# A change to a kernel

A Trainium2 kernel in raw Bass for eight cores. Each change is traced through the code before it is run; then its result is given, and at the end why.

## The inputs

From the reference program:

~~~python
kernel_name = 'mk_seq_preln_d1_jaxref_4096_63f434'
def setup_inputs(seed: int = 0):
    np.random.seed(seed)
    _w = jnp.asarray
    def _L0_attn_setup():
        import jax, jax.numpy as jnp
        import numpy as np
        HIDDEN = 4096
        NHQ = 32
        NHKV = 8
        HEAD_DIM = HIDDEN // NHQ
        THETA = 10000.0
        def _rope(x, theta_base):
            b, h, s, d = x.shape
            inv_freq = 1.0 / theta_base ** (jnp.arange(0, d, 2, dtype=jnp.float32)[:d // 2] / d)
            freqs = jnp.arange(s, dtype=jnp.float32)[:, None] * inv_freq[None, :]
            cos = jnp.cos(freqs).astype(x.dtype)
            sin = jnp.sin(freqs).astype(x.dtype)
            x1, x2 = (x[..., :d // 2], x[..., d // 2:])
            return jnp.concatenate([x1 * cos - x2 * sin, x2 * cos + x1 * sin], axis=-1)
        key = jax.random.key(seed)
        ks = jax.random.split(key, 5)
        std = 1.0 / np.sqrt(HIDDEN)
        x = jax.random.normal(ks[0], (2, 2048, HIDDEN), dtype=jnp.float32)
        Wq = jax.random.normal(ks[1], (HIDDEN, HIDDEN), dtype=jnp.float32) * std
        Wk = jax.random.normal(ks[2], (HIDDEN, NHKV * HEAD_DIM), dtype=jnp.float32) * std
        Wv = jax.random.normal(ks[3], (HIDDEN, NHKV * HEAD_DIM), dtype=jnp.float32) * std
        Wo = jax.random.normal(ks[4], (HIDDEN, HIDDEN), dtype=jnp.float32) * std
        return {'x': x, 'Wq': Wq, 'Wk': Wk, 'Wv': Wv, 'Wo': Wo}
    _L0_attn_in = _L0_attn_setup()
    def _L0_ffn_setup():
        import jax, jax.numpy as jnp
        import numpy as np
        LORA_R = 16
        SCALE = 16.0 / np.sqrt(16.0)
        NUM_EXPERTS = 4
        TOP_K = 2
        IN_F = 4096
        OUT_F = 4096
        key = jax.random.key(seed)
        k_x, k_a, k_b, k_r = jax.random.split(key, 4)
        x = jax.random.normal(k_x, (2, 2048, IN_F), dtype=jnp.float32)
        A = jax.random.normal(k_a, (NUM_EXPERTS, LORA_R, IN_F), dtype=jnp.float32) * (1.0 / np.sqrt(IN_F))
        B = jax.random.normal(k_b, (NUM_EXPERTS, OUT_F, LORA_R), dtype=jnp.float32) * 0.02
        Wr = jax.random.normal(k_r, (NUM_EXPERTS, IN_F), dtype=jnp.float32) * 0.02
        return {'x': x, 'A': A, 'B': B, 'Wr': Wr}
    _L0_ffn_in = _L0_ffn_setup()
    _d = {
        "L0_attn_x": _L0_attn_in["x"],
        "L0_attn_Wq": _L0_attn_in["Wq"],
        "L0_attn_Wk": _L0_attn_in["Wk"],
        "L0_attn_Wv": _L0_attn_in["Wv"],
        "L0_attn_Wo": _L0_attn_in["Wo"],
        "L0_ffn_A": _L0_ffn_in["A"],
        "L0_ffn_B": _L0_ffn_in["B"],
        "L0_ffn_Wr": _L0_ffn_in["Wr"],
    }
    _x0 = _d["L0_attn_x"]
    _d["L0_attn_x"] = jax.random.normal(jax.random.fold_in(jax.random.key(seed), 1), (8, 2048, 4096), dtype=_x0.dtype)
    del _x0
    return _d
~~~

## The kernel

This version passes the check below. Parts that the changes do not touch are left out, as marked.

~~~python
import numpy as np
import ml_dtypes
import concourse.bass as bass
import concourse.mybir as mybir
from concourse.bass_utils import run_bass_kernel_spmd
BFNP = ml_dtypes.bfloat16
F32 = mybir.dt.float32
F32R = mybir.dt.float32r
BF16 = mybir.dt.bfloat16
AX = mybir.AxisListType.X
OP = mybir.AluOpType
AF = mybir.ActivationFunctionType
NEG_SHIFT = -16.0
EPS = 1e-5
D = 4096
S = 2048
NCH = D // 128
NKV = 8
NG = 4
NT = S // 128
NE = 4
R = 16
ER = NE * R
EW = ER + NE + 1
SCL = float(1.0 / np.sqrt(128.0))
GQ = (1, 2, 3, 0)
TILES = tuple(4 * g + jl for g in range(NG) for jl in (3, 2, 1, 0))
STEPS = [(tp, j, i) for tp, j in enumerate(TILES) for i in range(j + 1)]
NSTEP = len(STEPS)
ENDS = [sum(j + 1 for j in TILES[:tp + 1]) - 1 for tp in range(NT)]
ONES_AT = {ENDS[tp] + 3: tp for tp in range(NT)}
OUT_AT = {ENDS[tp] + 5: tp for tp in range(NT)}
NTICK = NSTEP + 5
def stage_units(k):
    q = [(k, "Q", h, g) for h in range(4) for g in GQ]
    if k == 0:
        return [(k, c, 0, g) for g in range(NG) for c in "KV"] + q
    return q + [(k, c, 0, g) for c in "KV" for g in range(NG)]
UNITS = [u for k in range(NKV) for u in stage_units(k)]
NU = len(UNITS)
UNIT_NO = {u: n for n, u in enumerate(UNITS)}
ROPED = [u for u in UNITS if u[1] != "V"]
ROPE_NO = {u: n for n, u in enumerate(ROPED)}
HEADS = []
for u in UNITS:
    if u[:3] not in HEADS:
        HEADS.append(u[:3])
HEAD_NO = {hd: n for n, hd in enumerate(HEADS)}
FIRST_UNIT = {hd: min(n for n, u in enumerate(UNITS) if u[:3] == hd) for hd in HEADS}
FINAL_UNIT = {hd: max(n for n, u in enumerate(UNITS) if u[:3] == hd) for hd in HEADS}
NBLK = 4 * len(HEADS)
def ropes_ready(k, g):
    need = [(k, "K", 0, gg) for gg in range(g + 1)] + [(k, "Q", h, g) for h in range(4)]
    return max(ROPE_NO[u] for u in need) + 1
def adds_of(tp):
    return max(1, TILES[tp])
ADDS_THROUGH = [sum(adds_of(t) for t in range(tp + 1)) for tp in range(NT)]
ADDS_STAGE = ADDS_THROUGH[-1]
def adds_at(step):
    k, s = divmod(step, NSTEP)
    tp, j, i = STEPS[s]
    before = ADDS_THROUGH[tp] - adds_of(tp)
    return k * ADDS_STAGE + before + max(1, i)
def blk_slot(b):
    return b if b < 8 else (b - 8) % 7
def blk_fill(b):
    return sum(1 for x in range(b + 1) if blk_slot(x) == blk_slot(b))
def unit_ticks(n):
    k, pos = divmod(n, 24)
    if n < 24 or (n < NU and pos >= 16):
        return 0, 0, 0
    if n < NU:
        return k - 1, NTICK * pos // 16, NTICK * (pos + 1) // 16
    u = n - NU
    first = 0 if u == 0 else min(NTICK, 16 + 5 * (u - 1))
    return 7, first, min(NTICK, 16 + 5 * u)
def by_dve(n):
    return 2 + n % 2
def evacs_dve(n):
    return sum(by_dve(m) for m in range(n))
def evacs_act(n):
    return 4 * n - evacs_dve(n)
NH = 39
NW = 3
NOUT = 8
NPU = NG * 32
def deltas_in(u):
    g, j = divmod(u, 32)
    if g == 0 or j < 2 or j > 10:
        return range(0)
    a = 0 if j == 2 else 2 + 4 * (j - 3)
    return range((g - 1) * 32 + a, (g - 1) * 32 + min(32, 2 + 4 * (j - 2)))
def build_program():
    nc = bass.Bass("TRN2", target_bir_lowering=False)
    x_d = nc.dram_tensor("x", [S, D], F32, kind="ExternalInput").ap()
    xt_d = nc.dram_tensor("xt", [NG, 32, 128, 512], F32, kind="ExternalInput").ap()
    wqkv_d = nc.dram_tensor("wqkv", [NKV, 6, 128, D], F32, kind="ExternalInput").ap()
    wo_d = nc.dram_tensor("wo", [32, 128, D], F32, kind="ExternalInput").ap()
    awr_d = nc.dram_tensor("awr", [128, NCH * EW], F32, kind="ExternalInput").ap()
    bcat_d = nc.dram_tensor("bcat", [128, D // 2], F32, kind="ExternalInput").ap()
    cost_d = nc.dram_tensor("cost", [128, S], F32, kind="ExternalInput").ap()
    sint_d = nc.dram_tensor("sint", [128, S], F32, kind="ExternalInput").ap()
    iden_d = nc.dram_tensor("iden", [128, 128], BF16, kind="ExternalInput").ap()
    idenf_d = nc.dram_tensor("idenf", [EW, EW], F32, kind="ExternalInput").ap()
    tri_d = nc.dram_tensor("tri", [128, 128], BF16, kind="ExternalInput").ap()
    out_d = nc.dram_tensor("out", [NG, 32, 128, 512], F32, kind="ExternalOutput").ap()
    wos_d = nc.dram_tensor("wos", [32, 128, D], BF16, kind="Internal").ap()
    ao_d = nc.dram_tensor("aod", [NG, 128, 28 * 512], BF16, kind="Internal").ap()
    backing_h = nc.sbuf_tensor("backing", [128, 212800], mybir.dt.uint8).__enter__()
    base_addr = nc.lookup_mloc(backing_h).addr
    def at(name, cols, dtype, off):
        size = 2 if dtype == BF16 else 4
        assert off + cols * size <= 212800 and off % 4 == 0
        return nc.alloc_sbuf_tensor_at(name, [128, cols], dtype, offset=base_addr + off)
    XQ = 131072
    EO = XQ + 28672
    KO = EO + 4096
    TO = KO + 8192
    WR = TO + 16384
    ES = WR + 14336
    RC = ES + 4096
    TT = RC + 2048
    CO = TT + 2048
# ... lines 124 to 133 left out
    kt = at("kt", S, BF16, KO)
    vt = at("vt", S, BF16, KO + 4096)
    cost = at("cost_sb", S, F32, TO)
    sint = at("sint_sb", S, F32, TO + 8192)
# ... lines 138 to 140 left out
    rcp = [at(f"rcp{i}", 512, F32, ES + 2048 * i) for i in range(3)]
    tb = [at(f"t{i}", 512, BF16, TT + 1024 * i) for i in range(2)]
    onesf = at("onesf", 128, F32, TT)
    iden = at("iden_sb", 128, BF16, CO)
    tri = at("tri_sb", 128, BF16, CO + 256)
    onesr = at("onesr", 128, F32R, CO + 512)
# ... lines 147 to 157 left out
    h_off = ([28672, 30720] + [32768 + 2048 * i for i in range(16)]
             + [65536 + 8192 + 2048 * i for i in range(12)]
             + [3 * 32768 + 28672, 3 * 32768 + 30720] + [WR + 2048 * i for i in range(7)])
    h_free = ([UNIT_NO[(7, "V", 0, 0)]] * 2 + [UNIT_NO[(7, "V", 0, 1)]] * 16
              + [UNIT_NO[(7, "V", 0, 2)]] * 12 + [NU - 1] * 9)
    h = [at(f"h{i}", 512, F32, o) for i, o in enumerate(h_off)]
    wob = [at(f"wo{i}", D, BF16, o) for i, o in enumerate([TO, TO + 8192, 65536])]
    AQ = XQ + 4096
    awr = at("awr_sb", NCH * EW, BF16, AQ)
    shift = at("shift", 512, F32, AQ + 4416)
    ssq = at("ssq", 512, F32, AQ + 4416 + 2048)
    sq = at("sq", 512, F32, AQ + 4416 + 4096)
    dring = [at("d0", 512, BF16, AQ + 4416 + 6144), at("d1", 512, BF16, TT), at("d2", 512, BF16, TT + 1024)]
    csum = at("csum", EW, F32, AQ + 4416 + 7168)
    idenf = at("idenf_sb", EW, F32, AQ + 4416 + 7168 + 288)
    bcat = at("bcat_sb", D // 2, BF16, EO)
    midsb = at("midsb", 512, F32, KO)
    gcm = at("gcm", 272, F32, KO + 2048)
    gtmp = at("gtmp", 272, F32, KO + 3136)
    gmidT = at("gmidT", 512, BF16, KO + 4224)
    gmid = at("gmid", 256, BF16, KO + 5248)
    gsm = at("gsm", 128, F32, KO + 5760)
    bank = [nc.psum_tensor(f"bank{i}", [128, 512], F32).__enter__()[:, :] for i in range(8)]
    pbank, sbank, obank = bank[0:2], bank[2:4], bank[4:6]
    nbank, mbank = bank[6], bank[7]
    def obank_no(t):
        return (4, 5, 7)[t % NT % 3] if t < 7 * NT else 4 + t % 2
    def obank_of(t):
        return bank[obank_no(t)]
    def obank_before(t):
        return max([x for x in range(max(0, t - NT), t) if obank_no(x) == obank_no(t)], default=-1)
    lnbank = [b.bitcast(BF16) for b in bank[2:6]]
    mbank_bf = mbank.bitcast(BF16)
    dbank = bank[2:6]
    def sem(name):
        return nc.semaphore(name).__enter__()
    s_iden, s_tri, s_idf, s_xh = sem("iden_in"), sem("tri_in"), sem("idenf_in"), sem("x0_half_in")
    s_cos = [sem(f"cos{g}_in") for g in range(NG)]
    s_sin = [sem(f"sin{g}_in") for g in range(NG)]
    s_awr, s_bcat = sem("awr_in"), sem("bcat_in")
    s_x = [sem(f"x{i}_in") for i in range(4)]
    s_w = [sem(f"w{i}_in") for i in range(8)]
    s_conv = [sem(f"wo_kept{i}") for i in range(4)]
    s_aod = [sem(f"ao{g}_kept") for g in range(NG)]
    s_aol = [sem(f"ao{i}_in") for i in range(2)]
    s_wol = [sem(f"wo{i}_in") for i in range(NW)]
    s_xl = [sem(f"xt{i}_in") for i in range(NOUT)]
    s_out = [sem(f"out{i}_done") for i in range(NOUT)]
    s_cv, s_bn, s_ag, s_nm = sem("consts"), sem("bnstats"), sem("bnaggr"), sem("nmean_done")
    s_ln1, s_rs, s_xn = sem("lnvar"), sem("negmr_done"), sem("normed")
    s_tp, s_evd, s_eva = sem("tile_transposed"), sem("xnT_by_dve"), sem("xnT_by_act")
    s_prj, s_blk = sem("unit_done"), sem("block_used")
    s_rr, s_rope = sem("rope_products"), sem("rope_done")
    s_vT, s_vtp, s_ve = sem("vT_evac"), sem("v_transposed"), sem("v_evac")
    s_sc, s_ex, s_tri_v, s_pv, s_es = (sem("scores_done"), sem("exp_done"), sem("tri_done"),
                                       sem("pv_done"), sem("rowsum_add"))
    s_n, s_ln, s_rcp, s_ao = sem("rowsum_bcast"), sem("rowsum_ln"), sem("rowsum_rcp"), sem("ao_done")
    s_wo, s_h, s_hb = sem("wo_unit_done"), sem("resid_done"), sem("h0_cast")
    s_shm, s_sh, s_d = sem("shift_mm"), sem("shift_done"), sem("d_done")
    s_sq, s_ss = sem("square_done"), sem("square_sum")
    s_mid, s_me, s_st, s_cs, s_csd = (sem("mid_mm"), sem("mid_evac"), sem("token_stats"),
                                      sem("colsum_mm"), sem("colsum_evac"))
    s_gv, s_gr, s_gx, s_gt, s_gte = (sem("gate_ops"), sem("rstd2_done"), sem("gate_exp"),
                                     sem("gmidT_mm"), sem("gmidT_evac"))
    s_dl, s_la = sem("delta_mm"), sem("delta_add")
    def qhead(k, g, hh, p0=0, p1=128):
        return qslot[(k % 2, g)][p0:p1, hh * 512:(hh + 1) * 512]
    def qtile(k, g, jl):
        return qslot[(k % 2, g)][:, :].rearrange("p (h t) -> p h t", t=512)[
            :, :, jl * 128:(jl + 1) * 128]
    def heads4(ap):
        return ap.rearrange("p (h q) -> p h q", q=128)
    def xchunk(g, ci):
        if g == NG - 1:
            return xnT[:, g * NCH * 512:(g + 1) * NCH * 512].rearrange(
                "p (j c) -> p j c", j=4)[:, :, ci * 128:(ci + 1) * 128]
        return heads4(xnT[:, (g * NCH + ci) * 512:(g * NCH + ci + 1) * 512])
    def xnT_place(n, q):
        g, jl = divmod(n, 4)
        if g == NG - 1:
            c0 = g * NCH * 512 + jl * D + q * 1024
            return heads4(xnT[:, c0:c0 + 1024])
        return xnT[:, (g * NCH + q * 8) * 512:(g * NCH + q * 8 + 8) * 512].rearrange(
            "p (a t) -> p a t", t=512)[:, :, jl * 128:(jl + 1) * 128]
    def x_fill(n):
        return (n % 4, n // 4 + 1) if n < 12 else ((0, 4), (1, 4), (3, 4), (0, 5))[n - 12]
    def xs_half(n, half):
        if n == 14:
            return xsn[3][:, (4096 if half else 6144) + 0:(6144 if half else 8192)]
        return xsn[x_fill(n)[0]][:, half * 2048:(half + 1) * 2048]
    GATE_OPS = 18
    def tensor_program(e):
        def tile_transposes(n, q):
            src = xs_half(n, q // 2)
            e.wait_ge(s_xn, 2 * n + 2 if n == 14 else 2 * n + q // 2 + 1)
            if n and q < by_dve(n - 1):
                e.wait_ge(s_evd, evacs_dve(n - 1) + q + 1)
            elif n:
                e.wait_ge(s_eva, evacs_act(n - 1) + q - by_dve(n - 1) + 1)
            for c in range(8):
                m = nc.tensor.transpose(lnbank[q][:, c * 128:(c + 1) * 128],
                                        src[:, (q % 2 * 8 + c) * 128:(q % 2 * 8 + c + 1) * 128],
                                        iden[:, :])
            m.then_inc(s_tp, 1)
        def score(step):
            k, s = divmod(step, NSTEP)
            tp, j, i = STEPS[s]
            g, jl = divmod(j, 4)
            if tp % 4 == 0 and i == 0:
                e.wait_ge(s_rope, ropes_ready(k, g))
            if step >= 2:
                e.wait_ge(s_ex, step - 1)
            nc.tensor.matmul(heads4(sbank[step % 2]), kt[:, i * 128:(i + 1) * 128],
                             qtile(k, g, jl), start=True, stop=True).then_inc(s_sc, 1)
        def values(step):
            k, s = divmod(step, NSTEP)
            tp, j, i = STEPS[s]
            t = k * NT + tp
            if i == 0 and obank_before(t) >= 0:
                e.wait_ge(s_ao, obank_before(t) + 1)
            if i == 0 and tp == 2 and t < 7 * NT:
                e.wait_ge(s_ve, 4 * k + 4)
            if i == 0 and tp % 4 == 0:
                e.wait_ge(s_ve, k * 4 + j // 4 + 1)
            e.wait_ge(s_ex, step + 1)
            if i == j:
                e.wait_ge(s_tri_v, t + 1)
            nc.tensor.matmul(obank_of(t), vt[:, i * 128:(i + 1) * 128], ering[step % 4][:, :],
                             start=(i == 0), stop=(i == j)).then_inc(s_pv, 1)
        def row_sums(t):
            k, tp = divmod(t, NT)
            e.wait_ge(s_es, k * ADDS_STAGE + ADDS_THROUGH[tp])
            if t:
                e.wait_ge(s_ln, t)
            nc.tensor.matmul(nbank, onesr[:, :], esum[t % 3][:, :],
                             start=True, stop=True).then_inc(s_n, 1)
        def tick(k, s):
            if s < NSTEP:
                score(k * NSTEP + s)
            if s in ONES_AT:
                row_sums(k * NT + ONES_AT[s])
            if 3 <= s < NSTEP + 3:
                values(k * NSTEP + s - 3)
        def v_transposes(n):
            k, c, hh, g = UNITS[n]
            nv = k * 4 + g
            e.wait_ge(s_vT, nv + 1)
            if nv:
                e.wait_ge(s_ve, nv)
            if k and c == "V" and g == 0:
                e.wait_ge(s_ao, k * NT)
            for a in range(4):
                m = nc.tensor.transpose(mbank_bf[:, a * 128:(a + 1) * 128],
                                        tb[nv % 2][:, a * 128:(a + 1) * 128], iden[:, :])
            m.then_inc(s_vtp, 1)
        def tick_slots(n, span):
            k, a, b = unit_ticks(n)
            at_mm = {}
            for x in range(a, b):
                at_mm.setdefault((2 * (x - a) + 1) * span // (2 * (b - a)), []).append(x)
            return k, at_mm
        def bank_free(n):
            if n < 2:
                return
            u = UNITS[n - 2]
            if u[1] == "V":
                e.wait_ge(s_vT, u[0] * 4 + u[3] + 1)
            else:
                e.wait_ge(s_rr, 3 * (ROPE_NO[u] + 1))
        def delta_pair(d):
            g, j = divmod(d, 32)
            if d % 32 == 0:
                e.wait_ge(s_gte, g + 1)
            if d == 0:
                e.wait_ge(s_bcat, 16)
            if d >= 4:
                e.wait_ge(s_la, d - 2)
            block = slice((j // 2) * 128, (j // 2 + 1) * 128)
            nc.tensor.matmul(dbank[d % 4], bcat[0:64, block], gmidT[0:64, :],
                             start=True, stop=True).then_inc(s_dl, 1)
            nc.tensor.matmul(dbank[d % 4 + 1], bcat[64:128, block], gmidT[64:128, :],
                             start=True, stop=True).then_inc(s_dl, 1)
        def mid_product(u):
            g, j = divmod(u, 32)
            e.wait_ge(s_d, u + 1)
            if u == 0:
                e.wait_ge(s_awr, 16)
            nc.tensor.matmul(mbank[0:EW, :], awr[:, j * EW:(j + 1) * EW], dring[u % 3][:, :],
                             start=(j == 0), stop=(j == 31)).then_inc(s_mid, 1)
        def shift_product(g):
            e.wait_ge(s_hb, g + 1)
            if g == 0:
                e.wait_ge(s_ve, 4 * NKV)
            else:
                e.wait_ge(s_me, g)
            nc.tensor.matmul(mbank, onesb[:, :], dring[(g * 32) % 3][:, :],
                             start=True, stop=True).then_inc(s_shm, 1)
        def column_sums():
            e.wait_ge(s_ln, NKV * NT)
            for ci in range(NCH):
                m = nc.tensor.matmul(nbank[:, 0:EW], onesb[:, :], awr[:, ci * EW:(ci + 1) * EW],
                                     start=(ci == 0), stop=(ci == NCH - 1))
            m.then_inc(s_cs, 1)
        def token_stats(g):
            e.wait_ge(s_me, g + 1)
            e.wait_ge(s_ss, 31 * (g + 1))
            if g == 0:
                e.wait_ge(s_csd, 1)
                e.wait_ge(s_idf, 16)
            else:
                e.wait_ge(s_gv, GATE_OPS * g)
            for t in range(4):
                nc.tensor.transpose(nbank[:, t * EW:(t + 1) * EW],
                                    midsb[0:EW, t * 128:(t + 1) * 128], idenf[0:EW, 0:EW])
            for t in range(4):
                m = nc.tensor.matmul(nbank[:, 4 * EW + t:4 * EW + t + 1],
                                     ssq[:, t * 128:(t + 1) * 128], onec[:, 0:1],
                                     start=True, stop=True)
            m.then_inc(s_st, 1)
        def gmid_transposes(g):
            e.wait_ge(s_gv, GATE_OPS * (g + 1))
            if g == 0:
                e.wait_ge(s_ex, NKV * NSTEP)
            else:
                e.wait_ge(s_la, g * 32)
            for p0 in (0, 64):
                for t in range(4):
                    m = nc.tensor.matmul(dbank[3][p0:p0 + 64, t * 128:(t + 1) * 128],
                                         gmid[:, t * 64:(t + 1) * 64], iden[:, :],
                                         start=True, stop=True)
            m.then_inc(s_gt, 1)
        e.wait_ge(s_iden, 16)
# ... lines 390 to 392 left out
        for n, (k, c, hh, g) in enumerate(UNITS):
            hd = HEAD_NO[(k, c, hh)]
            first, final = n == FIRST_UNIT[(k, c, hh)], n == FINAL_UNIT[(k, c, hh)]
            ka, at_mm = tick_slots(n, 32)
            bank_free(n)
            if k == 0 and c == "K":
                e.wait_ge(s_evd, evacs_dve(4 * g + 4))
                e.wait_ge(s_eva, evacs_act(4 * g + 4))
            for ci in range(NCH):
                b = 4 * hd + ci // 8
                if first and ci % 8 == 0:
                    e.wait_ge(s_w[blk_slot(b)], 16 * blk_fill(b))
                m = nc.tensor.matmul(heads4(pbank[n % 2]),
                                     wblk[blk_slot(b)][:, (ci % 8) * 128:(ci % 8 + 1) * 128],
                                     xchunk(g, ci), start=(ci == 0), stop=(ci == NCH - 1))
                if ci == NCH - 1:
                    m.then_inc(s_prj, 1)
                elif final and ci % 8 == 7:
                    m.then_inc(s_blk, 1)
                for s in at_mm.get(ci, ()):
                    tick(ka, s)
                if ci % 4 == 3 and n < 6:
                    tile_transposes(4 + 2 * n + ci // 16, ci % 16 // 4)
                if ci == 15 and n and UNITS[n - 1][1] == "V":
                    v_transposes(n - 1)
        for u in range(NPU):
            g, j = divmod(u, 32)
            ka, at_mm = tick_slots(NU + u, 27 if u == 0 else 32)
            dl = list(deltas_in(u))
            if u >= 2:
                e.wait_ge(s_h, u - 1)
            else:
                bank_free(NU + u)
            if j == 0:
                e.wait_ge(s_aol[g % 2], 16 * (g // 2 + 1))
            e.wait_ge(s_wol[u % NW], 16 * (u // NW + 1))
            for ci in range(NCH):
                if j == 0 and ci == 28:
                    e.wait_ge(s_ao, 7 * NT + 4 * (g + 1))
                src = aoT[g % 2][:, ci * 512:(ci + 1) * 512] if ci < 28 else qhead(7, g, ci - 28)
                m = nc.tensor.matmul(pbank[u % 2], wob[u % NW][:, ci * 128:(ci + 1) * 128], src,
                                     start=(ci == 0), stop=(ci == NCH - 1))
                if ci == NCH - 1:
                    m.then_inc(s_wo, 1)
                for s in at_mm.get(ci, ()):
                    tick(ka, s)
                if u == 0 and ci == 15:
                    v_transposes(NU - 1)
                if ci == 13 and len(dl) == 4:
                    delta_pair(dl[0])
                if ci == 29 and len(dl):
                    delta_pair(dl[-2])
                if ci == 6 and j == 1 and g:
                    token_stats(g - 1)
                if ci == 8 and j == 2:
                    mid_product(u - 2)
                if ci == 12 and j == 2 and g:
                    gmid_transposes(g - 1)
                if ci == 16 and j == 1:
                    shift_product(g)
                if ci == 24 and u and j != 1:
                    mid_product(u - 1)
            if u == 31:
                column_sums()
        mid_product(NPU - 1)
        token_stats(NG - 1)
        gmid_transposes(NG - 1)
        for d in range(96, 128, 2):
            delta_pair(d)
    def scalar_program(e):
        def normalise(n, between):
# ... lines 464 to 472 left out
            e.wait_ge(s_nm, n + 1)
            nc.scalar.activation(negmr[p], nmean[p], AF.Identity, scale=rstd[p]).then_inc(s_rs, 1)
            e.wait_ge(s_rs, n + 1)
            a = 1 if n == 14 else 0
            nc.scalar.activation(xs_half(n, a), xs[b][:, a * 2048:(a + 1) * 2048], AF.Identity,
                                 bias=negmr[p], scale=rstd[p]).then_inc(s_xn, 1)
            between()
            e.wait_ge(s_xn, 2 * n + 1)
            nc.scalar.activation(xs_half(n, 1 - a), xs[b][:, (1 - a) * 2048:(2 - a) * 2048],
                                 AF.Identity, bias=negmr[p], scale=rstd[p]).then_inc(s_xn, 1)
        def evac_xnT(n):
            for q in range(by_dve(n), 4):
                e.wait_ge(s_tp, 4 * n + q + 1)
                nc.scalar.activation(xnT_place(n, q), heads4(lnbank[q]), AF.Identity).then_inc(s_eva, 1)
        def evac_vT(n):
            k, c, hh, g = UNITS[n]
            nv = k * 4 + g
            e.wait_ge(s_prj, n + 1)
            if k == 0:
                e.wait_ge(s_rope, ROPE_NO[(0, "K", 0, g)] + 1)
            else:
                e.wait_ge(s_rope, ROPE_NO[(k, "K", 0, NG - 1)] + 1)
            if nv >= 2:
                e.wait_ge(s_vtp, nv - 1)
            nc.scalar.activation(tb[nv % 2][:, :], pbank[n % 2], AF.Identity).then_inc(s_vT, 1)
        def evac_v(n):
            k, c, hh, g = UNITS[n]
            nv = k * 4 + g
            e.wait_ge(s_vtp, nv + 1)
            if k:
                e.wait_ge(s_pv, k * NSTEP)
            nc.scalar.activation(vt[:, g * 512:(g + 1) * 512], mbank_bf[:, 0:512],
                                 AF.Identity).then_inc(s_ve, 1)
        def exponentials(step):
            e.wait_ge(s_sc, step + 1)
            if step >= 4:
                e.wait_ge(s_pv, step - 3)
                e.wait_ge(s_es, adds_at(step - 4))
            nc.scalar.activation(ering[step % 4][:, :], sbank[step % 2], AF.Exp,
                                 bias=cvals[:, 3:4], scale=cvals[:, 2:3]).then_inc(s_ex, 1)
        def inverse_sums(t):
            e.wait_ge(s_n, t + 1)
            nc.scalar.activation(rcp[t % 3][:, :], nbank, AF.Ln).then_inc(s_ln, 1)
            e.wait_ge(s_ln, t + 1)
            nc.scalar.activation(rcp[t % 3][:, :], rcp[t % 3][:, :], AF.Exp, scale=-1.0).then_inc(s_rcp, 1)
        def tick(k, s):
            if s < NSTEP:
                exponentials(k * NSTEP + s)
            if s in ONES_AT:
                inverse_sums(k * NT + ONES_AT[s])
        def square(u):
            g, j = divmod(u, 32)
            e.wait_ge(s_d, u + 1)
            if j == 0:
                if g:
                    e.wait_ge(s_st, g)
                else:
                    e.wait_ge(s_aod[1], 16 * 7)
                nc.scalar.activation(ssq[:, :], dring[u % 3][:, :], AF.Square).then_inc(s_sq, 1)
                return
            if 31 * g + j - 1 >= 1:
                e.wait_ge(s_ss, 31 * g + j - 1)
            nc.scalar.activation(sq[:, :], dring[u % 3][:, :], AF.Square).then_inc(s_sq, 1)
        def evac_mid(g):
            e.wait_ge(s_mid, 32 * (g + 1))
            if g:
                e.wait_ge(s_st, g)
            nc.scalar.activation(midsb[0:EW, :], mbank[0:EW, :], AF.Identity).then_inc(s_me, 1)
        def gate_rows(g):
            e.wait_ge(s_gv, GATE_OPS * g + 4)
            nc.scalar.activation(gsm[:, 16:20], gsm[:, 12:16], AF.Ln,
                                 bias=cvals[:, 0:1]).then_inc(s_gr, 1)
            e.wait_ge(s_gr, 2 * g + 1)
            nc.scalar.activation(gsm[:, 20:24], gsm[:, 16:20], AF.Exp,
                                 scale=cvals[:, 1:2]).then_inc(s_gr, 1)
            e.wait_ge(s_gv, GATE_OPS * g + 13)
            nc.scalar.activation(gsm[:, 64:80], gsm[:, 48:64], AF.Exp).then_inc(s_gx, 1)
        def evac_gmidT(g):
            e.wait_ge(s_gt, g + 1)
            if g:
                e.wait_ge(s_dl, 32 * g)
            nc.scalar.activation(gmidT[:, :], dbank[3], AF.Identity).then_inc(s_gte, 1)
        e.wait_ge(s_cv, 8)
        nc.scalar.activation(small[:, 17:18], onec, AF.Ln)
        for n in range(NT):
            def between(n=n):
                if n:
                    evac_xnT(n - 1)
            normalise(n, between)
            if n in (8, 12):
                evac_vT(UNIT_NO[(0, "V", 0, (n - 8) // 4)])
            if n in (9, 13):
                evac_v(UNIT_NO[(0, "V", 0, (n - 9) // 4)])
        evac_xnT(NT - 1)
        evac_vT(UNIT_NO[(0, "V", 0, 2)])
        evac_v(UNIT_NO[(0, "V", 0, 2)])
        evac_vT(UNIT_NO[(0, "V", 0, 3)])
        for n in range(8, NU):
            k, a, b = unit_ticks(n)
            half = (a + b) // 2
            for s in range(a, half):
                tick(k, s)
            if UNITS[n - 1][1] == "V":
                evac_v(n - 1)
            for s in range(half, b):
                tick(k, s)
            if UNITS[n][1] == "V":
                evac_vT(n)
        for u in range(NPU):
            g, j = divmod(u, 32)
            k, a, b = unit_ticks(NU + u)
            early = (a + b) // 2 if u == 0 else min(b, a + 2)
            for s in range(a, early):
                tick(k, s)
            if u == 0:
                evac_v(NU - 1)
            if j == 2:
                square(u - 2)
            if u and j != 1:
                square(u - 1)
            for s in range(early, b):
                tick(k, s)
            if g and j == 0:
                evac_mid(g - 1)
            if g and j == 1:
                gate_rows(g - 1)
            if g and j == 2:
                evac_gmidT(g - 1)
        square(NPU - 1)
        evac_mid(NG - 1)
        gate_rows(NG - 1)
        evac_gmidT(NG - 1)
    def vector_program(e):
        def stats(n):
            p = n % 2
            b, fill = x_fill(n)
            if n:
                e.wait_ge(s_x[b], 16 * fill)
# ... lines 611 to 618 left out
            e.wait_ge(s_bn, 8 * (n + 1))
            if n >= 2:
                e.wait_ge(s_rs, n - 1)
            nc.vector.bn_aggr(agg[p], bst[:, :]).then_inc(s_ag, 1)
            e.wait_ge(s_ag, n + 1)
            nc.vector.tensor_scalar(nmean[p], agg[p][:, 0:1], -1.0, 0.0,
                                    OP.mult, OP.add).then_inc(s_nm, 1)
        def evac_xnT(n, q):
            e.wait_ge(s_tp, 4 * n + q + 1)
            nc.vector.tensor_copy(xnT_place(n, q), heads4(lnbank[q])).then_inc(s_evd, 1)
        def rope(n):
            k, c, hh, g = UNITS[n]
            no = ROPE_NO[UNITS[n]]
            p = pbank[n % 2]
            c0 = g * 512
            e.wait_ge(s_prj, n + 1)
            if k == 0 and c == "K":
                e.wait_ge(s_cos[g], 16)
                e.wait_ge(s_sin[g], 16)
            if no:
                e.wait_ge(s_rope, no)
            if k == 0 and c == "K" and g:
                e.wait_ge(s_vtp, g)
            elif (k == 0 and hh == 0 and g == GQ[0]) or (k and c == "Q" and hh == 0 and g == GQ[0]):
                e.wait_ge(s_vtp, 4 * k if k else 4)
            nc.vector.tensor_tensor(tb[0][:, :], p, cost[:, c0:c0 + 512], OP.mult).then_inc(s_rr, 1)
            nc.vector.tensor_tensor(tb[1][0:64, :], p[64:128, :], sint[64:128, c0:c0 + 512],
                                    OP.mult).then_inc(s_rr, 1)
            nc.vector.tensor_tensor(tb[1][64:128, :], p[0:64, :], sint[0:64, c0:c0 + 512],
                                    OP.mult).then_inc(s_rr, 1)
            if c == "K":
                dst = kt[:, c0:c0 + 512]
                if k:
                    e.wait_ge(s_sc, k * NSTEP)
            else:
                dst = qhead(k, g, hh)
                if g == 0 and k:
                    e.wait_ge(s_aod[0], 16 * k)
                elif g and k >= 2:
                    e.wait_ge(s_aod[g], 16 * (k - 1))
            e.wait_ge(s_rr, 3 * (no + 1))
            nc.vector.tensor_tensor(dst, tb[0][:, :], tb[1][:, :], OP.add).then_inc(s_rope, 1)
        def accumulate(step):
            k, s = divmod(step, NSTEP)
            tp, j, i = STEPS[s]
            t = k * NT + tp
            er = ering[step % 4]
            e.wait_ge(s_ex, step + 1)
# ... lines 667 to 673 left out
            if i <= 1 and t >= 3:
                e.wait_ge(s_ao, t - 2)
            if i == 0:
                nc.vector.tensor_copy(esum[t % 3][:, :], er[:, :]).then_inc(s_es, 1)
# ... lines 678 to 684 left out
        def attention_out(t):
            k, tp = divmod(t, NT)
            g, jl = divmod(TILES[tp], 4)
            e.wait_ge(s_rcp, t + 1)
            e.wait_ge(s_pv, k * NSTEP + ENDS[tp] + 1)
            nc.vector.tensor_tensor(qtile(k, g, jl), heads4(obank_of(t)), heads4(rcp[t % 3][:, :]),
                                    OP.mult).then_inc(s_ao, 1)
        def tick(k, s):
            if s in OUT_AT:
                attention_out(k * NT + OUT_AT[s])
            if s < NSTEP:
                accumulate(k * NSTEP + s)
        def residual(u):
            hs = h[u % NH]
            e.wait_ge(s_xl[u % NOUT], 16 * (u // NOUT + 1))
            e.wait_ge(s_wo, u + 1)
            nc.vector.tensor_tensor(hs[:, :], pbank[u % 2], hs[:, :], OP.add).then_inc(s_h, 1)
        def cast_first(g):
            u = g * 32
            e.wait_ge(s_h, u + 1)
            if u >= 3:
                e.wait_ge(s_mid, u - 2)
                e.wait_ge(s_sq, u - 2)
            else:
                e.wait_ge(s_aod[1], 16 * 7)
                e.wait_ge(s_aod[2], 16 * 7)
                e.wait_ge(s_aod[3], 16 * 7)
            nc.vector.tensor_copy(dring[u % 3][:, :], h[u % NH][:, :]).then_inc(s_hb, 1)
        def shift_copy(g):
            e.wait_ge(s_shm, g + 1)
            nc.vector.tensor_copy(shift[:, :], mbank).then_inc(s_sh, 1)
            e.wait_ge(s_sh, g + 1)
        def centre(u):
            e.wait_ge(s_h, u + 1)
            if u >= 3:
                e.wait_ge(s_mid, u - 2)
                e.wait_ge(s_sq, u - 2)
            elif u:
                e.wait_ge(s_vtp, 4 * NKV)
            nc.vector.tensor_tensor(dring[u % 3][:, :], h[u % NH][:, :], shift[:, :],
                                    OP.subtract).then_inc(s_d, 1)
        def gates(g):
            n0 = GATE_OPS * g
            mt = nbank[:, 0:4 * EW].rearrange("p (t v) -> p t v", v=EW)
            cm = gcm[:, :].rearrange("p (t v) -> p t v", v=EW - 1)
            tm = gtmp[:, :].rearrange("p (t v) -> p t v", v=EW - 1)
            lg = cm[:, :, ER:ER + NE]
            sums = [128, 4, EW - 1]
            four = [128, 4, NE]
            def row(c):
                return gsm[:, c:c + 4]
            def row3(c, shape):
                return row(c).unsqueeze(2).broadcast_to(shape)
            def grid(c):
                return gsm[:, c:c + 16].rearrange("p (t v) -> p t v", v=NE)
            e.wait_ge(s_st, g + 1)
            if g == 0:
                e.wait_ge(s_csd, 1)
            nc.vector.tensor_scalar(row(0).unsqueeze(2), mt[:, :, EW - 1:EW], 1.0 / D, 0.0,
                                    OP.mult, OP.add).then_inc(s_gv, 1)
            nc.vector.tensor_scalar(row(4), nbank[:, 4 * EW:4 * EW + 4], 1.0 / D, 0.0,
# ... lines 746 to 786 left out
        def add_delta(d):
            hs = h[d % NH]
            e.wait_ge(s_dl, d + 1)
            nc.vector.tensor_tensor(hs[:, :], dbank[d % 4], hs[:, :], OP.add).then_inc(s_la, 1)
# ... lines 791 to 799 left out
        e.wait_ge(s_cv, 8)
        for n in range(NT):
            stats(n)
            if n:
                for q in range(by_dve(n - 1)):
                    evac_xnT(n - 1, q)
            if n in (6, 10, 14):
                rope(UNIT_NO[(0, "K", 0, (n - 6) // 4)])
        for q in range(by_dve(NT - 1)):
            evac_xnT(NT - 1, q)
        rope(UNIT_NO[(0, "K", 0, 3)])
        e.wait_ge(s_tri, 16)
        for n in range(8, NU):
            k, a, b = unit_ticks(n)
            for s in range(a, b):
                tick(k, s)
            if UNITS[n][1] != "V":
                rope(n)
        for u in range(NPU):
            g, j = divmod(u, 32)
            k, a, b = unit_ticks(NU + u)
            for s in range(a, b):
                tick(k, s)
# ... lines 823 to 841 left out
    def sync_program(e):
        def load_x(n):
            b, fill = x_fill(n)
            if n >= 4:
                prev = max(m for m in range(n) if x_fill(m)[0] == b)
                e.wait_ge(s_tp, 4 * (prev + 1))
            if n == 0:
                e.dma_start(xs[0][:, 0:2048], x_d[0:128, 0:2048]).then_inc(s_xh, 16)
                e.dma_start(xs[0][:, 2048:4096], x_d[0:128, 2048:4096]).then_inc(s_x[0], 16)
                return
            e.dma_start(xs[b][:, :], x_d[n * 128:(n + 1) * 128, :]).then_inc(s_x[b], 16)
        def load_tables(g):
            cols = slice(g * 512, (g + 1) * 512)
            e.dma_start(cost[:, cols], cost_d[:, cols]).then_inc(s_cos[g], 16)
            e.dma_start(sint[:, cols], sint_d[:, cols]).then_inc(s_sin[g], 16)
        def load_wo(u):
            buf = u % NW
            if u == 0:
                e.wait_ge(s_rope, len(ROPED))
                for i in range(4):
                    e.wait_ge(s_conv[i], 16 * 32)
            elif u == 2:
                e.wait_ge(s_prj, UNIT_NO[(7, "V", 0, 2)] + 1)
            elif u >= NW:
                e.wait_ge(s_wo, u - NW + 1)
            e.dma_start(wob[buf][:, :], wos_d[u % 32:u % 32 + 1, :, :]).then_inc(s_wol[buf], 16)
        def load_ao(g):
            if g == 0:
                e.wait_ge(s_prj, UNIT_NO[(7, "V", 0, 0)] + 1)
            elif g == 1:
                e.wait_ge(s_prj, NU)
            else:
                e.wait_ge(s_wo, 32 * (g - 1))
            e.wait_ge(s_aod[g], 16 * 7)
            e.dma_start(aoT[g % 2][:, :], ao_d[g:g + 1, :, :]).then_inc(s_aol[g % 2], 16)
        def load_xt(u):
            g, j = divmod(u, 32)
            if u < NH:
                e.wait_ge(s_prj, h_free[u] + 1)
            else:
                e.wait_ge(s_out[(u - NH) % NOUT], 16 * ((u - NH) // NOUT + 1))
            if u >= NOUT:
                e.wait_ge(s_h, u - NOUT + 1)
            e.dma_start(h[u % NH][:, :], xt_d[g:g + 1, j:j + 1, :, :]).then_inc(s_xl[u % NOUT], 16)
        def store(d):
            g, j = divmod(d, 32)
            e.wait_ge(s_la, d + 1)
            if d >= NOUT:
                e.wait_ge(s_out[d % NOUT], 16 * (d // NOUT))
            e.dma_start(out_d[g:g + 1, j:j + 1, :, :], h[d % NH][:, :]).then_inc(s_out[d % NOUT], 16)
        load_x(0)
        e.dma_start(iden[:, :], iden_d[:, :]).then_inc(s_iden, 16)
        e.dma_start(tri[:, :], tri_d[:, :]).then_inc(s_tri, 16)
        for n in range(1, 4):
            load_x(n)
        for n in range(4, NT):
            load_x(n)
            if n % 4 == 0:
                load_tables(n // 4 - 1)
        load_tables(NG - 1)
        for k in range(7):
            for g in range(NG):
                e.wait_ge(s_ao, k * NT + 4 * (g + 1))
                e.dma_start(ao_d[g:g + 1, :, k * 2048:(k + 1) * 2048],
                            qslot[(k % 2, g)][:, :]).then_inc(s_aod[g], 16)
# ... lines 907 to 927 left out
    def gpsimd_program(e):
        conv = 0
        for b in range(NBLK):
            hd, q = divmod(b, 4)
            k, c, hh = HEADS[hd]
            col = {"Q": hh, "K": 4, "V": 5}[c]
            if b >= 8:
                prev = b - 8 if b < 15 else b - 7
# ... lines 936 to 957 left out
        for u in range(NPU):
# ... lines 959 to 964 left out
            if u == 30:
                e.wait_ge(s_pv, NKV * NSTEP)
                e.wait_ge(s_es, NKV * ADDS_STAGE)
                e.dma_start(bcat[:, :], bcat_d[:, :]).then_inc(s_bcat, 16)
    with nc.Block() as block:
        @block.tensor
        def _(e):
            tensor_program(e)
        @block.scalar
        def _(e):
            scalar_program(e)
        @block.vector
        def _(e):
            vector_program(e)
        @block.sync
        def _(e):
            sync_program(e)
        @block.gpsimd
        def _(e):
            gpsimd_program(e)
    return nc
def make_tables():
# ... lines 987 to 993 left out
    sint = np.ascontiguousarray(np.concatenate([sinv.T, -sinv.T], axis=0))
    iden = np.eye(128, dtype=np.float32).astype(BFNP)
    idenf = np.eye(EW, dtype=np.float32)
    m = np.arange(128)[:, None]
    q = np.arange(128)[None, :]
    tri = (q >= m).astype(np.float32).astype(BFNP)
    return cost, sint, iden, idenf, tri
def column_blocks(w):
    n = w.shape[1] // 128
    return np.ascontiguousarray(
        w.reshape(NCH, 128, n, 128).transpose(2, 1, 0, 3).reshape(n, 128, D))
def make_inputs(wq, wk, wv, wo, A, B, Wr):
    cost, sint, iden, idenf, tri = make_tables()
    q = column_blocks(wq).reshape(NKV, 4, 128, D)
    kk = column_blocks(wk).reshape(NKV, 1, 128, D)
    vv = column_blocks(wv).reshape(NKV, 1, 128, D)
    wqkv = np.ascontiguousarray(np.concatenate([q, kk, vv], axis=1))
    a = np.concatenate([A.transpose(2, 0, 1).reshape(D, ER), Wr.T,
# ... lines 1012 to 1017 left out
    return dict(wqkv=wqkv, wo=column_blocks(wo), awr=awr, bcat=bcat, cost=cost, sint=sint,
                iden=iden, idenf=idenf, tri=tri)
def kernel(L0_attn_x, L0_attn_Wq, L0_attn_Wk, L0_attn_Wv, L0_attn_Wo,
           L0_ffn_A, L0_ffn_B, L0_ffn_Wr):
# ... lines 1022 to 1043 left out
~~~

## The check

Each version is built for the chip and then run in the instruction-level simulator with its race detector on. The run must end, and the outputs must be finite and agree with the reference within bounds. A version can fail by a data race, a semaphore race, a deadlock, NaN or inf, wrong values, a read of memory that it has not written, or a refusal by the build. The simulator fills memory that was never written with NaN and refuses most reads of bytes that still belong to an earlier tile.

## Change 1, to the kernel above

~~~diff
--- before.py
+++ after.py
@@ -187,7 +187,6 @@
     def obank_before(t):
         return max([x for x in range(max(0, t - NT), t) if obank_no(x) == obank_no(t)], default=-1)
     lnbank = [b.bitcast(BF16) for b in bank[2:6]]
-    mbank_bf = mbank.bitcast(BF16)
     dbank = bank[2:6]
     def sem(name):
         return nc.semaphore(name).__enter__()
@@ -208,7 +207,7 @@
     s_tp, s_evd, s_eva = sem("tile_transposed"), sem("xnT_by_dve"), sem("xnT_by_act")
     s_prj, s_blk = sem("unit_done"), sem("block_used")
     s_rr, s_rope = sem("rope_products"), sem("rope_done")
-    s_vT, s_vtp, s_ve = sem("vT_evac"), sem("v_transposed"), sem("v_evac")
+    s_vT, s_vtd = sem("vT_evac"), [sem(f"v_turned{i}") for i in range(2)]
     s_sc, s_ex, s_tri_v, s_pv, s_es = (sem("scores_done"), sem("exp_done"), sem("tri_done"),
                                        sem("pv_done"), sem("rowsum_add"))
     s_n, s_ln, s_rcp, s_ao = sem("rowsum_bcast"), sem("rowsum_ln"), sem("rowsum_rcp"), sem("ao_done")
@@ -246,6 +245,10 @@
             return xsn[3][:, (4096 if half else 6144) + 0:(6144 if half else 8192)]
         return xsn[x_fill(n)[0]][:, half * 2048:(half + 1) * 2048]
     GATE_OPS = 18
+    def v_turned(e, n):
+        e.wait_ge(s_vtd[0], 64 * ((n + 1) // 2))
+        if n >= 2:
+            e.wait_ge(s_vtd[1], 64 * (n // 2))
     def tensor_program(e):
         def tile_transposes(n, q):
             src = xs_half(n, q // 2)
@@ -275,10 +278,8 @@
             t = k * NT + tp
             if i == 0 and obank_before(t) >= 0:
                 e.wait_ge(s_ao, obank_before(t) + 1)
-            if i == 0 and tp == 2 and t < 7 * NT:
-                e.wait_ge(s_ve, 4 * k + 4)
             if i == 0 and tp % 4 == 0:
-                e.wait_ge(s_ve, k * 4 + j // 4 + 1)
+                v_turned(e, k * 4 + j // 4 + 1)
             e.wait_ge(s_ex, step + 1)
             if i == j:
                 e.wait_ge(s_tri_v, t + 1)
@@ -298,18 +299,6 @@
                 row_sums(k * NT + ONES_AT[s])
             if 3 <= s < NSTEP + 3:
                 values(k * NSTEP + s - 3)
-        def v_transposes(n):
-            k, c, hh, g = UNITS[n]
-            nv = k * 4 + g
-            e.wait_ge(s_vT, nv + 1)
-            if nv:
-                e.wait_ge(s_ve, nv)
-            if k and c == "V" and g == 0:
-                e.wait_ge(s_ao, k * NT)
-            for a in range(4):
-                m = nc.tensor.transpose(mbank_bf[:, a * 128:(a + 1) * 128],
-                                        tb[nv % 2][:, a * 128:(a + 1) * 128], iden[:, :])
-            m.then_inc(s_vtp, 1)
         def tick_slots(n, span):
             k, a, b = unit_ticks(n)
             at_mm = {}
@@ -347,7 +336,7 @@
         def shift_product(g):
             e.wait_ge(s_hb, g + 1)
             if g == 0:
-                e.wait_ge(s_ve, 4 * NKV)
+                e.wait_ge(s_ao, 7 * NT)
             else:
                 e.wait_ge(s_me, g)
             nc.tensor.matmul(mbank, onesb[:, :], dring[(g * 32) % 3][:, :],
@@ -413,8 +402,6 @@
                     tick(ka, s)
                 if ci % 4 == 3 and n < 6:
                     tile_transposes(4 + 2 * n + ci // 16, ci % 16 // 4)
-                if ci == 15 and n and UNITS[n - 1][1] == "V":
-                    v_transposes(n - 1)
         for u in range(NPU):
             g, j = divmod(u, 32)
             ka, at_mm = tick_slots(NU + u, 27 if u == 0 else 32)
@@ -436,8 +423,6 @@
                     m.then_inc(s_wo, 1)
                 for s in at_mm.get(ci, ()):
                     tick(ka, s)
-                if u == 0 and ci == 15:
-                    v_transposes(NU - 1)
                 if ci == 13 and len(dl) == 4:
                     delta_pair(dl[0])
                 if ci == 29 and len(dl):
@@ -493,16 +478,17 @@
             else:
                 e.wait_ge(s_rope, ROPE_NO[(k, "K", 0, NG - 1)] + 1)
             if nv >= 2:
-                e.wait_ge(s_vtp, nv - 1)
+                e.wait_ge(s_vtd[nv % 2], 64 * (nv // 2))
             nc.scalar.activation(tb[nv % 2][:, :], pbank[n % 2], AF.Identity).then_inc(s_vT, 1)
-        def evac_v(n):
+        def turn_v(n):
             k, c, hh, g = UNITS[n]
             nv = k * 4 + g
-            e.wait_ge(s_vtp, nv + 1)
+            e.wait_ge(s_vT, nv + 1)
             if k:
                 e.wait_ge(s_pv, k * NSTEP)
-            nc.scalar.activation(vt[:, g * 512:(g + 1) * 512], mbank_bf[:, 0:512],
-                                 AF.Identity).then_inc(s_ve, 1)
+            for a in range(4):
+                e.dma_start(vt[:, g * 512 + a * 128:g * 512 + (a + 1) * 128],
+                            tb[nv % 2][:, a * 128:(a + 1) * 128], transpose=True).then_inc(s_vtd[nv % 2], 16)
         def exponentials(step):
             e.wait_ge(s_sc, step + 1)
             if step >= 4:
@@ -562,10 +548,10 @@
             if n in (8, 12):
                 evac_vT(UNIT_NO[(0, "V", 0, (n - 8) // 4)])
             if n in (9, 13):
-                evac_v(UNIT_NO[(0, "V", 0, (n - 9) // 4)])
+                turn_v(UNIT_NO[(0, "V", 0, (n - 9) // 4)])
         evac_xnT(NT - 1)
         evac_vT(UNIT_NO[(0, "V", 0, 2)])
-        evac_v(UNIT_NO[(0, "V", 0, 2)])
+        turn_v(UNIT_NO[(0, "V", 0, 2)])
         evac_vT(UNIT_NO[(0, "V", 0, 3)])
         for n in range(8, NU):
             k, a, b = unit_ticks(n)
@@ -573,7 +559,7 @@
             for s in range(a, half):
                 tick(k, s)
             if UNITS[n - 1][1] == "V":
-                evac_v(n - 1)
+                turn_v(n - 1)
             for s in range(half, b):
                 tick(k, s)
             if UNITS[n][1] == "V":
@@ -585,7 +571,7 @@
             for s in range(a, early):
                 tick(k, s)
             if u == 0:
-                evac_v(NU - 1)
+                turn_v(NU - 1)
             if j == 2:
                 square(u - 2)
             if u and j != 1:
@@ -638,9 +624,9 @@
             if no:
                 e.wait_ge(s_rope, no)
             if k == 0 and c == "K" and g:
-                e.wait_ge(s_vtp, g)
+                v_turned(e, g)
             elif (k == 0 and hh == 0 and g == GQ[0]) or (k and c == "Q" and hh == 0 and g == GQ[0]):
-                e.wait_ge(s_vtp, 4 * k if k else 4)
+                v_turned(e, 4 * k if k else 4)
             nc.vector.tensor_tensor(tb[0][:, :], p, cost[:, c0:c0 + 512], OP.mult).then_inc(s_rr, 1)
             nc.vector.tensor_tensor(tb[1][0:64, :], p[64:128, :], sint[64:128, c0:c0 + 512],
                                     OP.mult).then_inc(s_rr, 1)
@@ -720,7 +706,7 @@
                 e.wait_ge(s_mid, u - 2)
                 e.wait_ge(s_sq, u - 2)
             elif u:
-                e.wait_ge(s_vtp, 4 * NKV)
+                v_turned(e, 4 * NKV)
             nc.vector.tensor_tensor(dring[u % 3][:, :], h[u % NH][:, :], shift[:, :],
                                     OP.subtract).then_inc(s_d, 1)
         def gates(g):
~~~

### Trace

1. Hunks in order.
 - `mbank_bf` is dropped; bank 7 loses its bf16 view.
 - `s_vtp`, `s_ve` go; `s_vtd[0..1]` come, so the semaphore count is unchanged.
 - `v_turned(e, n)` is added: waits of 64 units on both semaphores.
 - `values` loses the `tp == 2` wait and takes `v_turned` for `s_ve`.
 - `v_transposes` and both call sites go, with their waits on `s_vT`, `s_ve` and `s_ao >= k*NT`.
 - `shift_product(0)` waits for `s_ao >= 112`.
 - `evac_vT` waits on `s_vtd[nv % 2]`; `evac_v` becomes `turn_v`, four DMA transposes from `tb[nv%2]` to `vt`, with calls at the same ScalarE places.
 - `rope` and `centre` take `v_turned` for `s_vtp`.

2. Operand legality. Each DMA moves a bf16 block [128,128] from SBUF to SBUF, issued by the ScalarE program. The Trainium skill's DMA page wants HWDGE, a 2-byte dtype, an SBUF destination, partitions in multiples of 16 and 32-byte alignment; it names ACT as an HWDGE issuer. Offsets: KO = 163840 and `vt` starts at 167936; steps are 256 and 1024 bytes. TT = 208896. All are multiples of 32 relative to `base_addr`, whose value is not printed. PSUM is not touched. Dim 0 is the partition on both sides. The operands fit the stated rules.

3. Is the result the same layout? `tb` holds V as [head dim, 512 tokens]. Block a transposed gives [128 tokens, 128 dims], at `vt[:, g*512 + a*128 ...]`. `values` reads `vt[:, i*128:(i+1)*128]` with i = 4g+a as the stationary operand, contracting over tokens. The removed path put transposed block a at column a*128 of the bank, then copied 512 columns to `g*512`. Same bytes at the same places.

4. Counts. A unit nv posts 4 × 16 = 64 on `s_vtd[nv % 2]`. After n units the even semaphore has 64·ceil(n/2), the odd 64·(n//2); `v_turned` asks exactly these. n=1: 64 and no second wait. n=3: 128, 64. n=32: 1024, 1024.

5. Can a partial count from a later unit meet a wait, the DMA page's warning on several transfers sharing a semaphore? The four DMAs of one unit share one, but every wait is for the full 64. Unit nv+2 is the next on that semaphore: its `evac_vT` waits `64 * ((nv+2) // 2)`, which is all of nv, and its DMAs follow that on the ScalarE. So nv=2 cannot post before nv=0 has posted 64, and nv=30 not before s_vtd[0] is 960. No mixing.

6. Does the DMA read `tb` after it is written? `turn_v` has `e.wait_ge(s_vT, nv + 1)` before `dma_start`, so ScalarE completion is awaited, not mere issue order. Closed.

7. Overwrites of `tb` while a DMA still reads.
 - Stage 0 is K0 V0 K1 V1 K2 V2 K3 V3. rope(K1) writes both halves after `v_turned(1)`; rope(K3) after `v_turned(3)`; the first Q, g = GQ[0] = 1, after `v_turned(4)`.
 - Stage k, first Q: `v_turned(4k)`; later ropes are chained by `s_rope`.
 - Within a stage V2 reuses `tb[0]`: `evac_vT` waits for nv-2.
 - `dring[1]` and `dring[2]` lie on TT; `centre(1)` and `centre(2)` wait `v_turned(32)`.
 All writers have a completion wait.

8. `vt` itself. The old readers: `turn_v` keeps `s_pv >= k*NSTEP` for k ≥ 1. New readers: tp = 0, 4, 8, 12 have j = 3, 7, 11, 15 and wait for 4k+1 … 4k+4 units; the tiles between use i up to the same 4g+3, and TensorE executes in order. At stage 7, tp 4 begins at step 10 and its value product at tick 13, wanting `v_turned(30)`. The late users of the region, `gmidT`, `gmid`, `gsm`, follow `token_stats(0)` at u = 33, after the last attention tick (16+5u reaches 141 at u = 25), hence after those `v_turned` waits. Some aliases before stage 0 sit in left-out lines; they are not judged.

9. Bank 7. What did the removed `tp == 2` wait guard? The bank against `evac_v`, which no longer reads it. The other users are output tiles with tp%3 == 2 for t < 112, `shift_product` and `mid_product`. Output reuse: t=18 has `obank_before` 14, so `s_ao >= 15`; t=2 has no predecessor. `shift_product(0)` must follow the last `attention_out` on bank 7, t = 110; `s_ao >= 112` covers it. `mid_product` waits `s_d`, after the `shift_copy` read. No collision left.

10. Was the removed `s_ao >= k*NT` wait needed elsewhere? It came before transposes into bank 7 only. Projection banks have `bank_free`, which still awaits `s_vT` for V units; banks 4 and 5 have `obank_before`; t=112 waits on 111 and t=113 on 109. Nothing printed leans on it.

11. Deadlock, stage 0. ScalarE at n=8 evacuates V0, needing `s_prj` 2 and rope K0 (VectorE n=6). At n=9, after evacuating tile 8, transposed in TensorE unit 2, it issues the V0 DMAs. VectorE wants them at n=10, after stats(10). TensorE unit 4 needs K1's products. ScalarE n=12 wants rope K1, then n=13 turns V1; rope K2 is at VectorE n=14. The tail runs turn V2, rope K3, evac V3, turn V3 at loop n=8, first Q rope. No cycle.

12. Deadlock, later stages. `turn_v` for V3 of stage k comes in the first unit of stage k+1, after ticks 0..3 on ScalarE. VectorE does its ticks 0..7 first, then rope waits. `turn_v` only waits on `s_vT` (already issued by ScalarE) and `s_pv` of an ended stage, so ScalarE moves on. For u=0, 8 of 16 ticks precede `turn_v(NU-1)`; those products need only group 0. `shift_product(0)` at u=1 wants 112 outputs: the last falls at tick 140 of stage 6, in stage-7 unit 15. All satisfiable.

13. Two transposing streams? The DMA page warns that concurrent streams corrupt each other. All printed transposes come from ScalarE, one stream; printed sync DMAs are plain. Left-out sync and gpsimd DMAs cannot be judged. Ordinary DMAs beside transposes need nothing, and no remote write is printed.

14. Weighing: no fault found. The riskiest new access is the asynchronous DMA read of `tb` against rope's next write, closed by `v_turned(e, g)` and `v_turned(e, 4 * k if k else 4)`. What remains is builder limits on an SBUF-source transpose and stale names in left-out lines. The forecast is a pass.

Verdict before the run: it passes the check (chance of passing: 86 in 100).

### Result

The version passed the check. It also gave the right result on a Trainium2 chip.

## Why change 1 passed

A near version failed with a semaphore race:

~~~text
SemaphoreRace: Activation (I-18200) waits for semaphore $170 v_turned >= 320, which can be met by Activation (I-18184) (incremented it to 272), Activation (I-18185) (incremented it to 288), Activation (I-18186) (incremented it to 304), Activation (I-18187) (incremented it to 320) and also by Activation (I-18194) (incremented it to 336), Activation (I-18195) (incremented it to 352), Activation (I-18196) (incremented it to 368), Activation (I-18197) (incremented it to 384): on hardware the wait may pass after either.
~~~

From that version to this one:

~~~diff
--- before.py
+++ after.py
@@ -208,5 +208,5 @@
     s_prj, s_blk = sem("unit_done"), sem("block_used")
     s_rr, s_rope = sem("rope_products"), sem("rope_done")
-    s_vT, s_vtd = sem("vT_evac"), sem("v_turned")
+    s_vT, s_vtd = sem("vT_evac"), [sem(f"v_turned{i}") for i in range(2)]
     s_sc, s_ex, s_tri_v, s_pv, s_es = (sem("scores_done"), sem("exp_done"), sem("tri_done"),
                                        sem("pv_done"), sem("rowsum_add"))
@@ -246,4 +246,8 @@
         return xsn[x_fill(n)[0]][:, half * 2048:(half + 1) * 2048]
     GATE_OPS = 18
+    def v_turned(e, n):
+        e.wait_ge(s_vtd[0], 64 * ((n + 1) // 2))
+        if n >= 2:
+            e.wait_ge(s_vtd[1], 64 * (n // 2))
     def tensor_program(e):
         def tile_transposes(n, q):
@@ -276,5 +280,5 @@
                 e.wait_ge(s_ao, obank_before(t) + 1)
             if i == 0 and tp % 4 == 0:
-                e.wait_ge(s_vtd, 64 * (k * 4 + j // 4 + 1))
+                v_turned(e, k * 4 + j // 4 + 1)
             e.wait_ge(s_ex, step + 1)
             if i == j:
@@ -475,5 +479,5 @@
                 e.wait_ge(s_rope, ROPE_NO[(k, "K", 0, NG - 1)] + 1)
             if nv >= 2:
-                e.wait_ge(s_vtd, 64 * (nv - 1))
+                e.wait_ge(s_vtd[nv % 2], 64 * (nv // 2))
             nc.scalar.activation(tb[nv % 2][:, :], pbank[n % 2], AF.Identity).then_inc(s_vT, 1)
         def turn_v(n):
@@ -485,5 +489,5 @@
             for a in range(4):
                 e.dma_start(vt[:, g * 512 + a * 128:g * 512 + (a + 1) * 128],
-                            tb[nv % 2][:, a * 128:(a + 1) * 128], transpose=True).then_inc(s_vtd, 16)
+                            tb[nv % 2][:, a * 128:(a + 1) * 128], transpose=True).then_inc(s_vtd[nv % 2], 16)
         def exponentials(step):
             e.wait_ge(s_sc, step + 1)
@@ -621,7 +625,7 @@
                 e.wait_ge(s_rope, no)
             if k == 0 and c == "K" and g:
-                e.wait_ge(s_vtd, 64 * g)
+                v_turned(e, g)
             elif (k == 0 and hh == 0 and g == GQ[0]) or (k and c == "Q" and hh == 0 and g == GQ[0]):
-                e.wait_ge(s_vtd, 64 * (4 * k if k else 4))
+                v_turned(e, 4 * k if k else 4)
             nc.vector.tensor_tensor(tb[0][:, :], p, cost[:, c0:c0 + 512], OP.mult).then_inc(s_rr, 1)
             nc.vector.tensor_tensor(tb[1][0:64, :], p[64:128, :], sint[64:128, c0:c0 + 512],
@@ -703,5 +707,5 @@
                 e.wait_ge(s_sq, u - 2)
             elif u:
-                e.wait_ge(s_vtd, 64 * 4 * NKV)
+                v_turned(e, 4 * NKV)
             nc.vector.tensor_tensor(dring[u % 3][:, :], h[u % NH][:, :], shift[:, :],
                                     OP.subtract).then_inc(s_d, 1)
~~~

The easiest place to break is the completion count of the new transposing DMAs. Each V unit posts 4 × 16 = 64 asynchronously, and a wait on one semaphore shared by all units can be filled by the wrong unit.

The near version had one `s_vtd`, and `evac_vT` waited `64 * (nv - 1)`. The message's wait for 320 fits nv = 6, which means units 0 to 4. At that point ScalarE has already issued unit 5's four DMAs. Its message lists two groups that can meet the wait: 272 to 320 (unit 4) and 336 to 384 (unit 5). The Trainium skill's DMA page warns of the same thing: two DMAs in flight on one semaphore can fill each other's count. `tb[0]` could then be overwritten while unit 4 is still being read.

Here `.then_inc(s_vtd[nv % 2], 16)` splits the units by parity, and `e.wait_ge(s_vtd[nv % 2], 64 * (nv // 2))` asks for every earlier unit on that semaphore. For nv = 6 that is 192 on `s_vtd[0]`, from units 0, 2 and 4. Unit 6 posts only after that wait, so no other increment can meet it. `v_turned` asks for exact totals of both parities, for example 64 and 64 at n = 2.

The trace in hindsight. The forecast was right. Steps 4 and 5 decided it: exact totals per parity, and unit nv+2 held until unit nv has posted all 64. That is the risk on which the near version fell.

Step 8 holds at "tp 4 begins at step 10 and its value product at tick 13". `TILES` starts 3, 2, 1, 0, so the first four tiles take 4+3+2+1 = 10 steps and tp 4 does begin at step 10; the product at tick 13 also holds. Its list of late users leaves out `gtmp`, whose last 128 bytes also lie on `vt`; `gates` uses it only after its wait on `s_st`, so the order stands.

The DMA page carries the warning of concurrent transposing streams that step 13 uses; the conclusion of the step holds.

Step 2's unprinted `base_addr`, step 8's aliases and step 13's left-out DMAs rested on unseen lines; the pass and the right result on the chip settle these for this run.

To carry over. When a compute engine's copy becomes asynchronous DMAs, check for each wait whether a later transfer on the same semaphore is ordered after neither the wait nor the increments that it counts; if one is, give each in-flight buffer its own semaphore and have its next writer wait for the full total.
